# A change to a kernel

A Trainium2 kernel in Tile for eight cores. Each change is traced through the code before it is run; then its result is given, and at the end why.

## The inputs

From the reference program:

~~~python
kernel_name = 'mk_prb_d1_jaxref_r8_29ecdc'
_drawn_inputs = setup_float32
def setup_float32(seed: int=0):
    np.random.seed(seed)
    _w = jnp.asarray
    def _L0_attn_setup():
        import jax, jax.numpy as jnp
        import numpy as np
        B, T, C, H = (2, 256, 128, 16)
        D = C // H
        def _alibi_slopes(n_heads):
            return 2.0 ** (-(8.0 / n_heads) * jnp.arange(1, n_heads + 1, dtype=jnp.float32))
        key = jax.random.key(0)
        k1, k2, k3 = jax.random.split(key, 3)
        return {'x': jax.random.normal(k1, (B, T, C), dtype=jnp.float32), 'w_attn': jax.random.normal(k2, (C, 3 * C), dtype=jnp.float32) * 0.02, 'b_attn': jnp.zeros((3 * C,), dtype=jnp.float32), 'w_proj': jax.random.normal(k3, (C, C), dtype=jnp.float32) * 0.02, 'b_proj': jnp.zeros((C,), dtype=jnp.float32)}
    _L0_attn_in = _L0_attn_setup()
    def _L0_ffn_setup():
        import jax, jax.numpy as jnp
        import numpy as np
        E, H, I = (8, 128, 512)
        B, S = (4, 256)
        key = jax.random.key(0)
        k0, k1, k2, k3 = jax.random.split(key, 4)
        s = 0.02
        return {'hidden_states': jax.random.normal(k0, (B, S, H), dtype=jnp.float32), 'w1': jax.random.normal(k1, (E, H, I), dtype=jnp.float32) * s, 'b1': jnp.zeros((E, I), dtype=jnp.float32), 'w2': jax.random.normal(k2, (E, I, H), dtype=jnp.float32) * s, 'b2': jnp.zeros((E, H), dtype=jnp.float32), 'wr': jax.random.normal(k3, (H, E), dtype=jnp.float32) * s, 'br': jnp.zeros((E,), dtype=jnp.float32)}
    _L0_ffn_in = _L0_ffn_setup()
    _d = {'L0_attn_x': _L0_attn_in['x'], 'L0_attn_w_attn': _L0_attn_in['w_attn'], 'L0_attn_b_attn': _L0_attn_in['b_attn'], 'L0_attn_w_proj': _L0_attn_in['w_proj'], 'L0_attn_b_proj': _L0_attn_in['b_proj'], 'L0_ffn_w1': _L0_ffn_in['w1'], 'L0_ffn_b1': _L0_ffn_in['b1'], 'L0_ffn_w2': _L0_ffn_in['w2'], 'L0_ffn_b2': _L0_ffn_in['b2'], 'L0_ffn_wr': _L0_ffn_in['wr'], 'L0_ffn_br': _L0_ffn_in['br']}
    _x0 = _d['L0_attn_x']
    _d['L0_attn_x'] = jax.random.normal(jax.random.fold_in(jax.random.key(0), 1), (8, 512, 128), dtype=_x0.dtype)
    del _x0
    return _d
def setup_float32(seed=0):
    import zlib
    import numpy as np
    out = dict(_drawn_inputs(seed))
    spreads = {'L0_attn_b_attn': (0.0, 0.382),
     'L0_attn_b_proj': (0.0, 0.1),
     'L0_ffn_b1': (0.0, 0.631),
     'L0_ffn_b2': (0.0, 0.1),
     'L0_ffn_br': (0.0, 0.1)}
    factors = {'L0_attn_w_attn': 3.866}
    for name, (base, spread) in spreads.items():
        noise = np.random.default_rng([zlib.crc32(name.encode()), seed]).standard_normal(out[name].shape)
        drawn = base * np.exp(spread * noise) if base else spread * noise
        out[name] = jnp.asarray(drawn.astype(out[name].dtype))
    for name, factor in factors.items():
        out[name] = (out[name] * factor).astype(out[name].dtype)
    return out
def setup_inputs():
    return {k: jnp.asarray(v).astype(jnp.bfloat16) for k, v in setup_float32(0).items()}
~~~

## The kernel

This version passes the check below. Parts that the changes do not touch are left out, as marked.

~~~python
import ml_dtypes
import numpy as np
import concourse.bass as bass
from concourse import mybir
from concourse.replica_groups import (
    PhysicalAddress,
    get_dma_mask_from_physical,
    logical_to_physical_core_id,
)
BF = mybir.dt.bfloat16
F16 = mybir.dt.float16
F32 = mybir.dt.float32
I32 = mybir.dt.int32
U32 = mybir.dt.uint32
AF = mybir.ActivationFunctionType
OP = mybir.AluOpType
AX = mybir.AxisListType
ET = mybir.EngineType
T, C, H, D = 512, 128, 16, 8
E, I = 8, 512
W = 64
ND = 7
NW = E + ND
S = NW * W
SC = float(1.0 / np.sqrt(8.0))
NF = 34
BIG = 1024.0
def input_shard_spec():
    return {"L0_attn_x": (("core_a", "core_b", "hbm"), None, None)}
def _bf(a):
    return np.asarray(a, dtype=np.float32).astype(ml_dtypes.bfloat16)
def _consts():
    p = np.arange(128)
    cb = np.zeros((128, 528), np.float32)
    cb[:, 400:528] = -32768.0 * (p[:, None] > p[None, :])
    cb[:, 0:128] = np.eye(128)
    cb[:, 128:256] = p[:, None] < p[None, :]
    cb[:, 256:384] = 1.0
    for h in range(H):
        lim = 71.0 - 32.0 * 2.0 ** (-(8.0 / H) * (h + 1))
        cb[8 * h : 8 * h + 8, 384 + h] = SC / lim
    cf = np.zeros((128, 148), np.float32)
    cf[:, 80:144] = (np.arange(8)[None, :] <= np.arange(8)[:, None]).reshape(1, 64)
    cf[:, 144] = p % 32
    cf[:, 0:8] = p[:, None] + 128 * np.arange(8)[None, :]
    cf[:, 8:16] = np.arange(8)[None, :]
    cf[:, 16:24] = 64 * np.arange(8)[None, :]
    cf[:, 24:80] = np.tile(64.0 * (1 + np.arange(7)), 8)[None, :]
    pos = np.arange(T)
    r = np.arange(1, 16)
    feat = np.zeros((NF, T + 2), np.float32)
    feat[0, 0:T] = 1.0
    feat[1, 0:T] = pos - pos % 2
    feat[2, 0:T] = pos % 2
    feat[3:18, 0:T] = pos[None, :] // 32 == r[:, None]
    feat[18:33, 0:T] = -BIG * (pos[None, :] // 32 < r[:, None])
    feat[33, 0:T] = 1.0
    feat[0, T] = 1.0
    feat[33, T + 1] = 1.0
    aug = np.zeros((NF - 1, 2, 4, 4, 32), np.float32)
    for h in range(H):
        g, j = divmod(h, 4)
        s = 2.0 ** (-(8.0 / H) * (h + 1)) * np.sqrt(8.0)
        s1 = float(_bf(s))
# ... lines 65 to 74 left out
            aug[3 + i, 1, g, j, 15 + i] = 1.0
            aug[18 + i, 0, g, j, 15 + i] = 1.0
    es = np.zeros((40, 512), np.float32)
    for e in range(8):
        es[e, 64 * e : 64 * e + 64] = 1.0
        es[32 + e, 64 * e : 64 * e + 64] = 1.0
    ft = np.einsum("rap,rt->pat", aug[1:, :, 0].reshape(NF - 2, 2, 128), feat[1 : NF - 1, 0:T])
    band = np.where(np.arange(896)[None, :] <= p[:, None] + 384, 0.0, -1e30)
    return _bf(band), _bf(cb), cf, _bf(feat), _bf(aug.reshape(NF - 1, 1024)), _bf(es), _bf(ft)
def kernel(tc, ins, outs):
    nc = tc.nc
    x = ins["L0_attn_x"]
    out = outs[0]
    band_n, cb_n, cf_n, feat_n, aug_n, es_n, ft_n = _consts()
    band_d = nc.inline_tensor(band_n, name="c_band")
    cb_d = nc.inline_tensor(cb_n, name="c_bf")
    cf_d = nc.inline_tensor(cf_n, name="c_f32")
    feat_d = nc.inline_tensor(feat_n, name="c_feat")
    aug_d = nc.inline_tensor(aug_n, name="c_aug")
    es_d = nc.inline_tensor(es_n, name="c_es")
    ft_d = nc.inline_tensor(ft_n.reshape(128, 1024), name="c_ft")
    mult, add, sub = OP.mult, OP.add, OP.subtract
    tri_of = lambda c: c[:, 80:144].rearrange("p (e i) -> p e i", i=8)
    area = -(-nc._sbuf_addr_for_side("left") // 32) * 32
    with (
        nc.sbuf_tensor("mine_area", [128, 512], BF),
        tc.sbuf_pool(name="sb", bufs=1) as sb,
        tc.sbuf_pool(name="pp", bufs=8) as pp,
        tc.psum_pool(name="ps", bufs=1) as ps,
        tc.manual_schedule(engines={ET.PE, ET.Activation, ET.DVE}),
    ):
        def t(shape, dt, name):
            return sb.tile(shape, dt, name=name)
        def misc(shape, dt, name):
            return ps.tile(shape, dt, name=name, tag="misc", bufs=2)
        nc.scalar.preload_act_table_set("natural_log_exp_and_others")
        xs = t([128, 4, 128], BF, "xs")
        nc.sync.dma_start(
            out=xs[:].rearrange("p (h k) c -> p h k c", k=2),
            in_=x[0].rearrange("(h p k) c -> p h k c", h=2, k=2),
        )
        cb = t([128, 528], BF, "cb")
        nc.scalar.dma_start(out=cb[:], in_=cb_d[:, :])
        wa = t([128, 384], BF, "wa")
        nc.sync.dma_start(out=wa[:], in_=ins["L0_attn_w_attn"][:, :])
        wr = t([128, 8], BF, "wr")
        nc.sync.dma_start(out=wr[:], in_=ins["L0_ffn_wr"][:, :])
        ident, ustr, ones = cb[:, 0:128], cb[:, 128:256], cb[:, 256:384]
        lim = cb[:, 384:400]
        ntri = cb[:, 400:528]
        wu = t([128, 512], BF, "wu")
        nc.vector.memset(wu[:].bitcast(U32), 0)
# ... lines 127 to 135 left out
        )
        ba = ins["L0_attn_b_attn"]
        nc.sync.dma_start(
            out=augl[NF - 1 : NF, :, :, :, 0:8].rearrange("r a g j d -> r (a g j) d"),
            in_=ba[0:256].rearrange("(r n d) -> r n d", r=1, d=8),
        )
        wqk = t([128, 2, 4, 4, 32], BF, "wqk")
        nc.gpsimd.memset(wqk[:].rearrange("p a g j d -> p (a g j d)").bitcast(U32), 0)
        nc.gpsimd.tensor_copy(
            out=wqk[:, :, :, :, 0:8].rearrange("p a g j d -> p (a g j) d"),
            in_=wa[:, 0:256].rearrange("p (n d) -> p n d", d=8),
# ... lines 147 to 149 left out
        v = t([128, 4, 16, 32], BF, "v")
        nc.gpsimd.memset(v[:].rearrange("p k h d -> p (k h d)").bitcast(U32), 0)
        nc.gpsimd.memset(v[:].rearrange("p k h d -> p (k h) d")[:, :, 8:9], 1.0)
        cf = t([128, 148], F32, "cf")
        nc.sync.dma_start(out=cf[:], in_=cf_d[:, :])
# ... lines 155 to 158 left out
        brb = t([128, 8], BF, "brb")
        nc.gpsimd.dma_start(out=brb[:], in_=ins["L0_ffn_br"][:].partition_broadcast(128))
        bvb = t([128, 16, 8], BF, "bvb")
        nc.gpsimd.dma_start(
            out=bvb[:].rearrange("p h d -> p (h d)"), in_=ba[256:384].partition_broadcast(128)
        )
        wp = t([128, 128], BF, "wp")
        nc.sync.dma_start(out=wp[:], in_=ins["L0_attn_w_proj"][:, :])
        w1s = t([128, 8, 512], BF, "w1s")
        w2s = t([128, 8, 4, 128], BF, "w2s")
        nc.sync.dma_start(out=w1s[:], in_=ins["L0_ffn_w1"].rearrange("e h i -> h e i"))
        nc.sync.dma_start(
            out=w2s[:], in_=ins["L0_ffn_w2"].rearrange("e (p k) c -> p e k c", k=4)
        )
        e8 = t([128, S], BF, "e8")
        nc.gpsimd.memset(e8[:, 0:512].bitcast(U32), 0)
        nc.gpsimd.dma_start(out=e8[0:40, 0:512], in_=es_d[:, :])
        b1s = t([128, 512], BF, "b1s")
        nc.gpsimd.memset(b1s[:].bitcast(U32), 0)
        for r in (0, 32):
            nc.gpsimd.dma_start(out=b1s[r : r + 8, :], in_=ins["L0_ffn_b1"][:, :])
        b2 = ins["L0_ffn_b2"]
        b2w = t([128, 8, 128], BF, "b2w")
        for h in range(2):
            nc.gpsimd.dma_start(
                out=b2w[64 * h : 64 * h + 64, 0:4, :],
                in_=b2[h::2, :].partition_broadcast(64),
            )
        bpb = t([128, 128], BF, "bpb")
        nc.gpsimd.dma_start(out=bpb[:], in_=ins["L0_attn_b_proj"][:].partition_broadcast(128))
        iot = t([128, S], F16, "iot")
        nc.gpsimd.iota(
            iot[:], pattern=[[1, S]], base=0, channel_multiplier=0,
            allow_small_or_imprecise_dtypes=True,
        )
        ones16 = t([128, 128], F16, "ones16")
        nc.gpsimd.memset(ones16[:], 1.0)
        id16 = t([128, 128], F16, "id16")
        nc.gpsimd.tensor_copy(out=id16[:], in_=ident)
        xb = t([128, 4, 128], F32, "xb")
        every = t([128, 8, 512], BF, "every")
        nc.gpsimd.memset(every[:].rearrange("p r f -> p (r f)").bitcast(U32), 0)
        st = t([128, 4, 6], F32, "st")
        mv = t([128, 4, 2], F32, "mv")
# ... lines 203 to 208 left out
        def warm(n, tag="misc"):
            wu_ps = ps.tile([128, 512], F32, name="wu_ps", tag=tag, bufs=2)
            for i in range(n):
                nc.tensor.matmul(
                    wu_ps[:], lhsT=wu[:, 0:128], rhs=wu[:], start=True, stop=True
                )
        def aug_mm(dst, a, g):
            nc.tensor.matmul(
                dst, lhsT=augl[:, a, g].rearrange("r j d -> r (j d)"), rhs=feat[:, 0:T],
                start=True, stop=False,
            )
        def w_mm(dst, a, g, rhs, start):
            nc.tensor.matmul(
                dst, lhsT=wqk[:, a, g].rearrange("p j d -> p (j d)"), rhs=rhs,
                start=start, stop=True,
            )
# ... lines 225 to 231 left out
        def route_logits():
# ... lines 233 to 241 left out
            nc.vector.tensor_tensor(
                out=lg[:], in0=l1[:], in1=brb[:].unsqueeze(1).to_broadcast(bc8), op=add
            )
        def route_max():
            for k in range(4):
                nc.vector.max(out=m8[:, k, :], in_=lg[:, k, :])
            for k in range(4):
                nc.vector.max_index(out=ix[:, k, :], in_max=m8[:, k, :], in_values=lg[:, k, :])
        def route_mask():
            ef = t([128, 4], F32, "ef")
            nc.vector.tensor_copy(out=ef[:], in_=ix[:, :, 0])
            gt = t([128, 4], F32, "gt")
            nc.vector.tensor_tensor(out=gt[:], in0=m8[:, :, 1], in1=m8[:, :, 0], op=sub)
            nc.vector.tensor_tensor(
                out=msk[:], in0=io8.unsqueeze(1).to_broadcast(bc8),
                in1=ef[:].unsqueeze(2).to_broadcast(bc8), op=OP.is_equal,
            )
            nc.scalar.activation(out=ge[:], in_=gt[:], func=AF.Exp)
        def gates():
            nc.vector.tensor_scalar(out=ge[:], in0=ge[:], scalar1=1.0, scalar2=None, op0=add)
            nc.vector.reciprocal(out=gate[:], in_=ge[:])
        babs = t([128, 2], F32, "babs")
        limb = t([128, 16], F32, "limb")
        def bias_bound():
            nc.vector.tensor_reduce(
                out=babs[:], in_=bcol[:, 0:2].unsqueeze(2), axis=AX.X, op=OP.max,
                apply_absolute_value=True,
            )
            nc.vector.tensor_scalar(
                out=limb[:], in0=lim, scalar1=babs[:, 1:2], scalar2=None, op0=mult
            )
        warm(5, "y")
        xT_ps = misc([128, 512], BF, "xT_ps")
        for k in range(4):
            nc.tensor.transpose(xT_ps[:, k * 128 : k * 128 + 128], xs[:, k, :], ident)
# ... lines 277 to 280 left out
        warm(3, "y")
        rt_ps = misc([128, 5, 8], F32, "rt_ps")
        for k in range(4):
            nc.tensor.matmul(
# ... lines 285 to 288 left out
        pq0 = [ps.tile([128, 512], F32, name=f"pq0{a}", tag="sc", bufs=2) for a in range(2)]
# ... lines 290 to 293 left out
        for h in range(2):
            xnT_ps = ps.tile([128, 2, 128], BF, name="xnT_ps", tag="y" if h else "misc", bufs=2)
# ... lines 296 to 301 left out
            dst = xnT[:, 256 * h : 256 * h + 256].rearrange("p (a k) -> p a k", k=2)
            src = xnT_ps[:].rearrange("p k a -> p a k")
            if h == 0:
                nc.scalar.activation(out=dst, in_=src, func=AF.Copy)
            else:
                route_logits()
                bias_bound()
                nc.vector.tensor_copy(out=dst, in_=src)
        route_max()
        ck = [ps.tile([128, 512], F32, name=f"ck{a}", tag="y", bufs=2) for a in range(2)]
# ... lines 312 to 323 left out
        nc.vector.scalar_tensor_tensor(
            out=bnr[:], in0=lim, scalar=mx[1][:], in1=limb[:], op0=mult, op1=add
        )
        bnl = t([128, 1], BF, "bnl")
        nc.vector.tensor_tensor(out=bnl[:], in0=mx[0][:], in1=babs[:, 0:1], op=add)
        col_ps = misc([128, 2, 4, 2], F32, "col_ps")
        for i in range(2):
            for g in range(4):
# ... lines 332 to 345 left out
        def bound():
            bnd_ps = misc([128, 16], F32, "bnd_ps")
            nc.tensor.matmul(
                bnd_ps[:], lhsT=bnl[:].to_broadcast([128, 128]), rhs=bnr[:], start=True, stop=True
            )
            junk = t([128, 16], F32, "junk")
            nc.vector.tensor_scalar(
                out=junk[:], in0=bnd_ps[:], scalar1=1.0, scalar2=SC, op0=OP.is_le, op1=mult,
                accum_out=esc[:],
            )
# ... lines 356 to 359 left out
            nc.vector.tensor_scalar(
                out=xnS[:], in0=xnT[:], scalar1=safe[:], scalar2=None, op0=mult
            )
            nc.vector.scalar_tensor_tensor(
                out=col[:], in0=cols[:, 1], scalar=safe[:], in1=cols[:, 0], op0=mult, op1=add
            )
            nc.vector.tensor_scalar(
                out=flag[:], in0=safe[0:1, :], scalar1=-1.0, scalar2=1.0, op0=mult, op1=add
            )
        def values():
            vp = ps.tile([128, 4, 128], F32, name="vp", tag="y", bufs=2)
            for k in range(4):
                nc.tensor.matmul(
                    vp[:, k, :], lhsT=xnT[:, k * 128 : k * 128 + 128], rhs=wa[:, 256:384],
                    start=True, stop=True,
                )
            nc.vector.tensor_tensor(
                out=v[:, :, :, 0:8], in0=vp[:].rearrange("p k (h d) -> p k h d", d=8),
                in1=bvb[:].unsqueeze(1).to_broadcast([128, 4, 16, 8]), op=add,
            )
        def project(g, sides=(0, 1), tag="misc"):
            for a in sides:
                pq = ps.tile([128, 512], F32, name="pq", tag=tag, bufs=2)
                w_mm(pq[:], a, g, xnT[:] if a else xnS[:], True)
                nc.vector.scalar_tensor_tensor(
                    out=qk[:, g, a], in0=pq[:], scalar=col[:, g, a : a + 1], in1=ft[:, a],
                    op0=add, op1=add,
                )
        def proj_bias():
            nc.gpsimd.tensor_tensor(
                out=xb[:], in0=xs[:], in1=bpb[:].unsqueeze(1).to_broadcast([128, 4, 128]), op=add
            )
        dl = t([128, 8], F32, "dl")
# ... lines 393 to 398 left out
        def ranks():
            rk = ps.tile([128, 5, 8], F32, name="rk", tag="y", bufs=2)
            nc.tensor.matmul(
                rk[:, 0:4, :], lhsT=ustr, rhs=msk[:], start=True, stop=False, skip_group_check=True
            )
            for k in range(4):
                nc.tensor.matmul(
                    rk[:, k + 1 : 5, :], lhsT=ones,
                    rhs=msk[:, k : k + 1, :].to_broadcast([128, 4 - k, 8]),
                    start=False, stop=(k == 3), skip_group_check=True,
                )
            nc.vector.tensor_copy(out=rkt[:], in_=rk[:])
        def windows():
# ... lines 412 to 417 left out
            ext = t([128, 8], F32, "ext")
            nc.vector.tensor_reduce(out=ext[:], in_=cmp[:], axis=AX.X, op=add)
            cum = t([128, 8, 8], F32, "cum")
            nc.vector.tensor_tensor(
# ... lines 422 to 424 left out
            exe = t([128, 8], F32, "exe")
            nc.vector.tensor_tensor(out=exe[:], in0=ext[:], in1=io8, op=add)
            nc.vector.tensor_reduce(out=wend[:], in_=cum[:], axis=AX.X, op=add)
            rke = t(bc8, F32, "rke")
            nc.vector.tensor_tensor(
                out=rke[:], in0=rkt[:, 0:4, :], in1=e64.unsqueeze(1).to_broadcast(bc8), op=add
            )
            ew = t([128, 7, 8], F32, "ew")
# ... lines 433 to 436 left out
            nc.vector.scalar_tensor_tensor(
                out=dl[:], in0=wend[:], scalar=7.0, in1=exe[:], op0=add, op1=sub
            )
            nc.vector.tensor_reduce(out=ewr[:], in_=ew[:], axis=AX.X, op=add)
            sel = t(bc8, F32, "sel")
            nc.vector.scalar_tensor_tensor(
# ... lines 443 to 446 left out
            nc.vector.tensor_scalar(
                out=ewi[:], in0=ewr[:], scalar1=7.0, scalar2=None, op0=OP.min
            )
            nc.vector.scalar_tensor_tensor(
                out=sel[:], in0=sel[:], scalar=64.0, in1=rke[:], op0=mult, op1=add
            )
            nc.vector.tensor_tensor(out=sel[:], in0=sel[:], in1=msk[:], op=mult)
            nc.vector.tensor_reduce(out=slot[:], in_=sel[:], axis=AX.X, op=add)
            _, regs = nc.values_load_multi_w_load_instructions(
                ewi[0:1, :], engines=[ET.SP], min_val=0, max_val=7,
                skip_runtime_bounds_check_because="clamped to 0..7 above",
            )
            for w in range(ND):
                nc.sync.dma_start(
                    out=w1d[:, w, :],
                    in_=ins["L0_ffn_w1"][bass.ds(regs[w], 1), :, :].rearrange("e h i -> h (e i)"),
                )
                nc.sync.dma_start(
                    out=w2d[:, w, :],
                    in_=ins["L0_ffn_w2"][bass.ds(regs[w], 1), :, :].rearrange(
                        "e (p k) c -> p (e k c)", k=4
                    ),
# ... lines 469 to 476 left out
        def dyn_onehot():
            nc.vector.tensor_scalar(
                out=e8[:, 512:S].rearrange("e (w s) -> e w s", s=64),
                in0=ewr[:].unsqueeze(2).to_broadcast([128, 7, 64]),
                scalar1=cf[:, 144:145], scalar2=None, op0=OP.is_equal,
            )
        pm = t([128, 4, S], BF, "pm")
# ... lines 484 to 487 left out
        def gather_matrix(i):
            lo, hi = ((0, 512), (512, S))[i]
            for k in range(4):
                nc.vector.tensor_scalar(
                    out=pm[:, k, lo:hi], in0=iot[:, lo:hi], scalar1=slot[:, k : k + 1],
                    scalar2=None, op0=OP.is_equal,
                )
        parts = {}
        def gather(i, half, tag):
            lo, hi = ((0, 512), (512, S))[i]
            if half == 0:
                parts[i] = ps.tile([128, 512], F32, name="xg_ps", tag=tag, bufs=2)
            for k in (2 * half, 2 * half + 1):
                nc.tensor.matmul(
                    parts[i][:, 0 : hi - lo], lhsT=xn[:, k, :], rhs=pm[:, k, lo:hi],
                    start=(k == 0), stop=(k == 3),
                )
            if half:
                nc.vector.tensor_copy(out=xg[:, lo:hi], in_=parts[i][:, 0 : hi - lo])
        def slot_diag():
            for k in range(4):
                nc.vector.tensor_scalar(
                    out=dg[:, k, :], in0=id16[:], scalar1=slot[:, k : k + 1], scalar2=None, op0=mult
                )
        def slots_bc():
            sl_ps = misc([128, 512], F32, "sl_ps")
            nc.tensor.matmul(
                sl_ps[:], lhsT=ones16[:], rhs=dg[:].rearrange("p k c -> p (k c)"),
                start=True, stop=True,
            )
            nc.vector.tensor_copy(out=slb[:], in_=sl_ps[:])
        def scatter_matrix(js):
            for j in js:
                nc.vector.tensor_scalar(
                    out=ptm[:, j, :], in0=slb[:], scalar1=iop[:, j : j + 1], scalar2=None,
                    op0=OP.is_equal,
                )
        hs = t([128, NW, 4, 64], BF, "hs")
        y2 = t([128, 8, 128], BF, "y2")
        nc.gpsimd.memset(y2[64:128, 7, :], 0.0)
        def w1c(w, k):
            src = w1s[:, w, :] if w < E else w1d[:, w - E, :]
            return src[:, k::4]
        def w2c(w, k):
            return w2s[:, w, k, :] if w < E else w2d[:, w - E, k * 128 : k * 128 + 128]
        def up(h_ps, w0, nw):
            for k, r in ((0, 0), (2, 32), (1, 0), (3, 32)):
# ... lines 535 to 547 left out
        def act(h_ps, w0, nw):
            nc.scalar.activation(
                out=hs[:, w0 : w0 + nw].rearrange("p w k s -> p k w s"),
                in_=h_ps[:, :, 0:nw, :], func=AF.Gelu,
            )
        def down(w0, nw, tag):
            y2p = ps.tile([128, 2, 128], F32, name="y2p", tag=tag, bufs=2)
            for w in range(w0, w0 + nw, 2):
                for k in range(4):
                    for o, ww in ((0, w), (64, w + 1)):
                        if ww < w0 + nw:
                            nc.tensor.matmul(
                                y2p[o : o + 64, (w - w0) // 2, :], lhsT=hs[:, ww, k, :],
                                rhs=w2c(ww, k), start=(k == 0), stop=(k == 3),
                                skip_group_check=True,
                            )
            j0, n = w0 // 2, nw // 2
            nc.vector.tensor_tensor(
                out=y2[:, j0 : j0 + n, :], in0=y2p[:, 0:n, :], in1=b2w[:, j0 : j0 + n, :], op=add
            )
            if nw % 2:
                nc.vector.tensor_tensor(
                    out=y2[0:64, j0 + n, :], in0=y2p[0:64, n, :], in1=b2w[0:64, j0 + n, :], op=add
                )
        yn = t([128, 4, 4, 4, 8], BF, "yn")
        yT = t([128, 512], BF, "yT")
        pre = t([128, 4, 128], F32, "pre")
        mine_t, late = (
            nc.alloc_sbuf_tensor_at("mine", [128, 512], BF, offset=area) for _ in range(2)
        )
        mine = mine_t[:, :].rearrange("p (k c) -> p k c", c=128)
        def exact_attention():
            for g in range(4):
                qe = t([128, 2, 512], BF, "qe")
                for a in range(2):
                    pe = ps.tile([128, 512], F32, name="pe", tag="y", bufs=2)
                    aug_mm(pe[:], a, g)
                    w_mm(pe[:], a, g, xnT[:], False)
                    nc.scalar.activation(out=qe[:, a], in_=pe[:], func=AF.Copy)
                ytg = t([128, 512], BF, "ytg")
                for qt in range(4):
                    n = qt * 128 + 128
                    ye = ps.tile([128, 128], F32, name="ye", tag="y", bufs=2)
                    for jp in range(2):
                        se = ps.tile([128, 2, 512], F32, name="se", tag="sc", bufs=2)
                        for i in range(2):
                            o = 32 * (2 * jp + i)
                            nc.tensor.matmul(
                                se[:, i, 0:n], lhsT=qe[o : o + 15, 0, qt * 128 : n],
                                rhs=qe[o : o + 15, 1, 0:n], start=True, stop=False,
                                skip_group_check=True,
                            )
                            nc.tensor.matmul(
                                se[:, i, 0:n], lhsT=ident, rhs=band[:, 384 - qt * 128 : 512],
# ... lines 602 to 604 left out
                        nc.scalar.activation(
                            out=sf[:, :, 0:n], in_=se[:, :, 0:n], func=AF.Copy, scale=SC
                        )
                        top = t([128, 2], F32, "top")
# ... lines 609 to 611 left out
                        nc.vector.tensor_scalar(
                            out=top[:], in0=top[:], scalar1=-1.0, scalar2=None, op0=mult
                        )
                        pr_e = t([128, 2, 512], BF, "pr_e")
# ... lines 616 to 620 left out
                        tr = ps.tile([128, 2, 4, 128], BF, name="tr", tag="y", bufs=2)
# ... lines 622 to 639 left out
                ys = ps.tile([128, 4, 4, 32], BF, name="ys", tag="y", bufs=2)
# ... lines 641 to 646 left out
                rf = t([128, 4, 4, 1], F32, "rf")
                nc.scalar.activation(out=rf[:], in_=yf[:, :, :, 8:9], func=AF.Ln)
                nc.scalar.activation(out=rf[:], in_=rf[:], func=AF.Exp, scale=-1.0)
                nc.vector.tensor_tensor(
                    out=yn[:, :, g], in0=yf[:, :, :, 0:8],
                    in1=rf[:].to_broadcast([128, 4, 4, 8]), op=mult,
                )
            yp_ps = ps.tile([128, 512], BF, name="yp_ps", tag="y", bufs=2)
            for k in range(4):
                nc.tensor.transpose(
                    yp_ps[:, k * 128 : k * 128 + 128], yn[:, k].rearrange("p g j d -> p (g j d)"),
                    ident,
                )
            nc.scalar.activation(out=yT[:], in_=yp_ps[:], func=AF.Copy)
            po = ps.tile([128, 4, 128], F32, name="po", tag="y", bufs=2)
            for k in range(4):
                o = 256 * (k // 2)
                nc.tensor.matmul(
                    po[:, k, :], lhsT=yT[:, o + k % 2 : o + 256 : 2], rhs=wp[:],
                    start=True, stop=True,
                )
            pof = t([128, 4, 128], F32, "pof")
            nc.scalar.activation(out=pof[:], in_=po[:], func=AF.Copy)
            last = nc.vector.tensor_tensor(
                out=late[:, :], in0=pof[:].rearrange("p k c -> p (k c)"),
                in1=pre[:].rearrange("p k c -> p (k c)"), op=add,
            )
            tc.add_manual_dep(
                nc.vector.drain().then_inc(exact_done, 1).ins, last.ins.name,
                mybir.DependencyInfo(mybir.DependencyClass.Sync, mybir.DependencyReason.DATA),
            )
            nc.scalar.wait_ge(exact_done, 1)
        pts = {}
        pool_last = [None]
        kbs_of = ((0,), (1,), (2, 3))
        def scores(us):
            g, r = divmod(us[0], 6)
            kbs = kbs_of[r // 2]
            n = sum((4 - kb) * 128 for kb in kbs)
            tiles = [ps.tile([128, 2, 512], F32, name="s_ps", tag="sc", bufs=2) for _ in us]
            col = 0
            for kb in kbs:
                nn = (4 - kb) * 128
                for u, s_ps in zip(us, tiles):
                    for i in range(2):
                        o = 32 * (2 * (u % 2) + i)
                        nc.tensor.matmul(
                            s_ps[:, i, col : col + nn],
                            lhsT=qk[o : o + 30, g, 1, kb * 128 : kb * 128 + 128],
                            rhs=qk[o : o + 30, g, 0, kb * 128 : 512],
                            start=True, stop=u < 23, skip_group_check=True,
                        )
                col += nn
            if us[-1] == 23:
                for i in range(2):
                    nc.tensor.matmul(
                        tiles[-1][:, i, :].rearrange("p (b c) -> p b c", c=256)[:, :, 0:128],
                        lhsT=ident, rhs=ntri.unsqueeze(1).to_broadcast([128, 2, 128]),
                        start=False, stop=True, skip_group_check=True,
                    )
            if us[0] == 0:
                bound()
            for u, s_ps in zip(us, tiles):
                p = pp.tile([128, 2, 512], BF, name="p")
                nc.scalar.activation(
                    out=p[:, :, 0:n], in_=s_ps[:, :, 0:n], func=AF.Exp,
                    scale=esc[:] if g == 0 else SC,
                )
                if u < 23:
                    mask(u, p)
                pts.setdefault(u // 2, []).append(p)
        def mask(u, p):
            for c in (0, 256)[: 1 + (u % 6 > 3)]:
                pool_last[0] = nc.gpsimd.affine_select(
                    out=p[:, :, c : c + 128], in_=p[:, :, c : c + 128],
                    pattern=[[0, 2], [1, 128]],
                    compare_op=OP.is_ge, fill=0.0, base=0, channel_multiplier=-1,
                )
        def pv(n, pts, yq):
            g, r = divmod(n, 3)
            col = 0
            for kb in kbs_of[r]:
                for j in range(4):
                    for qt in range(kb, 4):
                        c = col + (qt - kb) * 128
                        nc.tensor.matmul(
                            yq[:, qt, j, :], lhsT=pts[j // 2][:, j % 2, c : c + 128],
                            rhs=v[:, kb, 4 * g + j, 0:9],
                            start=(kb == 0 and j == 0 and qt == 0), stop=(kb == qt),
                            skip_group_check=True,
                        )
                col += (4 - kb) * 128
        def normalize(g, yq, a, n):
            rec = t([128, n, 4, 1], F32, f"rec{n}")
            nc.vector.reciprocal(out=rec[:], in_=yq[:, a : a + n, :, 8:9])
            nc.vector.tensor_tensor(
                out=yn[:, a : a + n, g], in0=yq[:, a : a + n, :, 0:8],
                in1=rec[:].to_broadcast([128, n, 4, 8]), op=mult,
            )
        def finish(i, tag):
            yT_ps = ps.tile([128, 256], BF, name="yT_ps", tag=tag, bufs=2)
            for k in range(2):
                nc.tensor.transpose(
                    yT_ps[:, k * 128 : k * 128 + 128],
                    yn[:, 2 * i + k].rearrange("p g j d -> p (g j d)"), ident,
                )
            dst = yT[:, 256 * i : 256 * i + 256]
            if i:
                nc.scalar.activation(out=dst, in_=yT_ps[:], func=AF.Copy)
            else:
                nc.vector.tensor_copy(out=dst, in_=yT_ps[:])
        def project_out(i, tag):
            pr = ps.tile([128, 2, 128], F32, name="pr", tag=tag, bufs=2)
            for k in range(2):
                nc.tensor.matmul(
                    pr[:, k, :], lhsT=yT[:, 256 * i + k : 256 * i + 256 : 2], rhs=wp[:],
                    start=True, stop=True,
                )
            nc.vector.tensor_tensor(
                out=mine[:, 2 * i : 2 * i + 2], in0=pr[:], in1=pre[:, 2 * i : 2 * i + 2], op=add
            )
        exact_done = tc.alloc_semaphore("exact_done")
        unsafe = []
        def load_flag():
            for engines in ([ET.Pool], [ET.PE, ET.Activation, ET.DVE])[len(unsafe) :][:1]:
                _, regs = nc.values_load_multi_w_load_instructions(
                    flag[:], engines=engines, min_val=0, max_val=1,
                    skip_runtime_bounds_check_because="the flag is 0 or 1",
                )
                unsafe.append(regs[0])
        hA = []
        def early_up():
            for i in range(2):
                hA.append(misc([128, 4, 2, 64], F32, "hA"))
            for k in range(4):
                for i in range(2):
                    nc.tensor.matmul(
                        hA[i][:, k], lhsT=b1s[32 * i : 32 * i + 32, k::4],
                        rhs=e8[32 * i : 32 * i + 32, i * 128 : i * 128 + 128].rearrange(
                            "e (w s) -> e w s", s=64
                        ),
                        start=(k == 0), stop=False, skip_group_check=True,
                    )
            for w in range(4):
                for k in range(4):
# ... lines 792 to 796 left out
        def up_act(w0, nw):
            h = ps.tile([128, 4, 4, 64], F32, name="h_ps", tag="sc", bufs=2)
            up(h, w0, nw)
            act(h, w0, nw)
        acc = None
        def pv_of(*ns):
            nonlocal acc
            for n in ns:
                g, r = divmod(n, 3)
                if r == 0:
                    acc = ps.tile([128, 4, 4, 9], F32, name="yq", tag="y", bufs=2)
                pv(n, pts.pop(n), acc)
                if n == 11:
                    normalize(g, acc, 2, 2)
                elif n == 10:
                    normalize(g, acc, 0, 2)
                elif r == 2:
                    normalize(g, acc, 0, 4)
        mo = None
        def scatter(js):
            nonlocal mo
            if mo is None:
                mo = misc([128, 4, 128], F32, "mo")
            for k in range(4):
                for j in js:
                    nc.tensor.matmul(
                        mo[:, k, :], lhsT=ptm[:, j, k * 128 : k * 128 + 128],
                        rhs=y2[:, j, :], start=(j == 0 and k == 0), stop=(j == 7), skip_group_check=True,
                    )
        def gated():
            for k in range(4):
                nc.vector.scalar_tensor_tensor(
                    out=pre[:, k, :], in0=mo[:, k, :], scalar=gate[:, k : k + 1], in1=xb[:, k, :],
                    op0=mult, op1=add,
                )
        def experts():
            act(hA[0], 0, 2)
            act(hA[1], 2, 2)
            up_act(4, 4)
            up_act(8, 4)
            project(2, tag="y")
            slots_bc()
            up_act(12, 3)
            pv_of(3)
            project(3)
            pv_of(4)
            pv_of(5)
        def dummy(n, tag="y"):
            return lambda: warm(n, tag)
        fill = {
            1: [lambda: project(1, (1,)), dummy(1), lambda: project(1, (0,)), values, ranks],
            3: [dummy(4, "misc"), windows],
            5: [gates, lambda: gather_matrix(0), lambda: pv_of(0), dummy(1, "misc")],
            7: [lambda: pv_of(1), lambda: gather(0, 0, "y"), lambda: gather(0, 1, "y"), lambda: gather_matrix(1)],
            9: [lambda: pv_of(2), dummy(2, "misc"), dyn_onehot, slot_diag],
            11: [lambda: gather(1, 0, "y"), lambda: gather(1, 1, "y"), early_up, proj_bias, experts, lambda: scatter_matrix(range(4))],
            13: [lambda: down(0, 4, "misc"), lambda: down(4, 4, "misc"), dummy(1, "misc")],
            15: [lambda: pv_of(6), lambda: down(8, 4, "misc"), dummy(2, "misc"), lambda: scatter_matrix(range(4, 8))],
            17: [lambda: pv_of(7), lambda: down(12, 3, "misc"), lambda: scatter((0, 1))],
            19: [lambda: pv_of(8), lambda: scatter((2, 3, 4)), load_flag],
            21: [lambda: pv_of(9), lambda: scatter((5, 6, 7)), gated],
            23: [lambda: pv_of(10), lambda: finish(0, "misc")],
        }
        def units(lo, hi, step):
            for u in range(lo, hi, step):
                for w in range(u, u + step):
                    scores([w])
                for f in fill.get(u + step - 1, ()):
                    f()
        warm(2)
        units(0, 12, 2)
        with tc.collective(replica_groups=[list(range(8))], shared_outs=[every[:]], sems=3) as cc:
            cc.rebase()
            few = lambda m: sum(1 << k for k in [k for k in range(16) if m >> k & 1][:8])
            def send(i):
                for arm in tc.SwitchCoreId([ET.Pool]):
                    base = arm.logical - arm.logical % 8
                    phys = [logical_to_physical_core_id(base + r, arm.node_id_4) for r in range(8)]
                    root = PhysicalAddress.from_phys(phys[0])
                    rank = arm.logical % 8
                    masks = [few(get_dma_mask_from_physical(q, phys[0])) for q in phys]
                    part = lambda k: mine[:, 2 * k : 2 * k + 2].rearrange("p k c -> p (k c)")
                    if rank:
                        cc.remote_dma(
                            every[:, rank, i * 256 : i * 256 + 256], part(i),
                            remote_sem=cc.sems[i], pid=root.pnc, routing_id=root.rid,
                            dma_engine_mask=masks[rank], local_sem=cc.sems[2],
                        )
                        cc.wait_inc(
                            cc.sems[2], 8, acquire_for_writing=[part(i)], block_collective=i == 1,
                        )
                    else:
                        if i == 0:
                            cc.wait_entry_barrier(synchronizes=[every[:]])
                        cc.wait_inc(
                            cc.sems[i], 8 * 7,
                            acquire=[every[:, :, i * 256 : i * 256 + 256]],
                        )
            units(12, 24, 2)
            with tc.manual_schedule(engines={ET.Pool}):
                gate_wait = nc.gpsimd.wait_ge(exact_done, unsafe[0])
                tc.add_manual_dep(
                    gate_wait.ins, pool_last[0].ins.name,
                    mybir.DependencyInfo(
                        mybir.DependencyClass.NoSync, mybir.DependencyReason.SCHED_ONLY
                    ),
                )
                pv_of(11)
                project_out(0, "misc")
                send(0)
                finish(1, "misc")
                project_out(1, "misc")
                send(1)
        load_flag()
        with tc.If(unsafe[1] == 1):
            exact_attention()
        ov = out[:, :, :].rearrange("b (h p k) c -> h p b (k c)", h=2, k=2)
        for i in range(2):
            nc.scalar.dma_start(
                out=ov[i, :, 0], in_=mine[:, 2 * i : 2 * i + 2].rearrange("p k c -> p (k c)")
            )
        for arm in tc.SwitchCoreId([ET.SP]):
            for i in range(0 if arm.logical % 8 else 2):
                nc.sync.dma_start(
                    out=ov[i, :, 1:8], in_=every[:, 1:8, 256 * i : 256 * i + 256]
                )
~~~

## The check

Each version is built for the chip and then run in the instruction-level simulator with its race detector on. The run must end, and the outputs must be finite and agree with the reference within bounds. A version can fail by a data race, a semaphore race, a deadlock, NaN or inf, wrong values, a read of memory that it has not written, or a refusal by the build. The simulator fills memory that was never written with NaN and refuses most reads of bytes that still belong to an earlier tile. Tile gives a tile its slot at its first write; tiles of one tag take their slots in the order in which the code first writes them, while other ready work may be reordered; a deadlock over slots is found when the kernel is built. The race detector takes semaphore waits and drains, with what follows from them, as order. Queue order serves between TensorE's matmuls and transposes, except in the row-tile case below; on another engine it does not order a compute instruction's write after an earlier compute instruction's read, whatever the distance. It also counts as data races, when nothing orders them, two engines on one PSUM bank and 32-partition quadrant, reads included; two matmuls from different row tiles of one tiling mode into one bank and quadrant; and two Pool instructions in which different Q7 cores both read or both write the same 16 partitions, the cores being counted from each operand's start partition. A wait on an engine's compute instruction covers its earlier compute instructions. Most reads of SBUF or PSUM bytes last written under another tensor's name are refused, padding included.

## Change 1, to the kernel above

~~~diff
--- before.py
+++ after.py
@@ -38,7 +38,7 @@
     cb[:, 256:384] = 1.0
     for h in range(H):
         lim = 71.0 - 32.0 * 2.0 ** (-(8.0 / H) * (h + 1))
-        cb[8 * h : 8 * h + 8, 384 + h] = SC / lim
+        cb[8 * h : 8 * h + 8, 384 + h] = 1000 * SC / lim
     cf = np.zeros((128, 148), np.float32)
     cf[:, 80:144] = (np.arange(8)[None, :] <= np.arange(8)[:, None]).reshape(1, 64)
     cf[:, 144] = p % 32
@@ -95,9 +95,7 @@
     ft_d = nc.inline_tensor(ft_n.reshape(128, 1024), name="c_ft")
     mult, add, sub = OP.mult, OP.add, OP.subtract
     tri_of = lambda c: c[:, 80:144].rearrange("p (e i) -> p e i", i=8)
-    area = -(-nc._sbuf_addr_for_side("left") // 32) * 32
     with (
-        nc.sbuf_tensor("mine_area", [128, 512], BF),
         tc.sbuf_pool(name="sb", bufs=1) as sb,
         tc.sbuf_pool(name="pp", bufs=8) as pp,
         tc.psum_pool(name="ps", bufs=1) as ps,
@@ -572,10 +570,8 @@
         yn = t([128, 4, 4, 4, 8], BF, "yn")
         yT = t([128, 512], BF, "yT")
         pre = t([128, 4, 128], F32, "pre")
-        mine_t, late = (
-            nc.alloc_sbuf_tensor_at("mine", [128, 512], BF, offset=area) for _ in range(2)
-        )
-        mine = mine_t[:, :].rearrange("p (k c) -> p k c", c=128)
+        mine = t([128, 4, 128], BF, "mine")
+        exact = t([128, 4, 128], BF, "exact")
         def exact_attention():
             for g in range(4):
                 qe = t([128, 2, 512], BF, "qe")
@@ -667,17 +663,8 @@
                 )
             pof = t([128, 4, 128], F32, "pof")
             nc.scalar.activation(out=pof[:], in_=po[:], func=AF.Copy)
-            last = nc.vector.tensor_tensor(
-                out=late[:, :], in0=pof[:].rearrange("p k c -> p (k c)"),
-                in1=pre[:].rearrange("p k c -> p (k c)"), op=add,
-            )
-            tc.add_manual_dep(
-                nc.vector.drain().then_inc(exact_done, 1).ins, last.ins.name,
-                mybir.DependencyInfo(mybir.DependencyClass.Sync, mybir.DependencyReason.DATA),
-            )
-            nc.scalar.wait_ge(exact_done, 1)
+            nc.vector.tensor_tensor(out=exact[:], in0=pof[:], in1=pre[:], op=add)
         pts = {}
-        pool_last = [None]
         kbs_of = ((0,), (1,), (2, 3))
         def scores(us):
             g, r = divmod(us[0], 6)
@@ -717,7 +704,7 @@
                 pts.setdefault(u // 2, []).append(p)
         def mask(u, p):
             for c in (0, 256)[: 1 + (u % 6 > 3)]:
-                pool_last[0] = nc.gpsimd.affine_select(
+                nc.gpsimd.affine_select(
                     out=p[:, :, c : c + 128], in_=p[:, :, c : c + 128],
                     pattern=[[0, 2], [1, 128]],
                     compare_op=OP.is_ge, fill=0.0, base=0, channel_multiplier=-1,
@@ -765,7 +752,6 @@
             nc.vector.tensor_tensor(
                 out=mine[:, 2 * i : 2 * i + 2], in0=pr[:], in1=pre[:, 2 * i : 2 * i + 2], op=add
             )
-        exact_done = tc.alloc_semaphore("exact_done")
         unsafe = []
         def load_flag():
             for engines in ([ET.Pool], [ET.PE, ET.Activation, ET.DVE])[len(unsafe) :][:1]:
@@ -868,53 +854,55 @@
         with tc.collective(replica_groups=[list(range(8))], shared_outs=[every[:]], sems=3) as cc:
             cc.rebase()
             few = lambda m: sum(1 << k for k in [k for k in range(16) if m >> k & 1][:8])
-            def send(i):
+            def places(arm):
+                base = arm.logical - arm.logical % 8
+                phys = [logical_to_physical_core_id(base + r, arm.node_id_4) for r in range(8)]
+                return arm.logical % 8, phys
+            def send(src):
                 for arm in tc.SwitchCoreId([ET.Pool]):
-                    base = arm.logical - arm.logical % 8
-                    phys = [logical_to_physical_core_id(base + r, arm.node_id_4) for r in range(8)]
+                    rank, phys = places(arm)
                     root = PhysicalAddress.from_phys(phys[0])
-                    rank = arm.logical % 8
-                    masks = [few(get_dma_mask_from_physical(q, phys[0])) for q in phys]
-                    part = lambda k: mine[:, 2 * k : 2 * k + 2].rearrange("p k c -> p (k c)")
+                    for i in range(2 if rank else 0):
+                        part = src[:, 2 * i : 2 * i + 2].rearrange("p k c -> p (k c)")
+                        cc.remote_dma(
+                            every[:, rank, i * 256 : i * 256 + 256], part,
+                            remote_sem=cc.sems[i], pid=root.pnc, routing_id=root.rid,
+                            dma_engine_mask=few(get_dma_mask_from_physical(phys[rank], phys[0])),
+                            local_sem=cc.sems[2],
+                        )
                     if rank:
-                        cc.remote_dma(
-                            every[:, rank, i * 256 : i * 256 + 256], part(i),
-                            remote_sem=cc.sems[i], pid=root.pnc, routing_id=root.rid,
-                            dma_engine_mask=masks[rank], local_sem=cc.sems[2],
-                        )
                         cc.wait_inc(
-                            cc.sems[2], 8, acquire_for_writing=[part(i)], block_collective=i == 1,
-                        )
-                    else:
-                        if i == 0:
-                            cc.wait_entry_barrier(synchronizes=[every[:]])
-                        cc.wait_inc(
-                            cc.sems[i], 8 * 7,
-                            acquire=[every[:, :, i * 256 : i * 256 + 256]],
+                            cc.sems[2], 16,
+                            acquire_for_writing=[src[:].rearrange("p k c -> p (k c)")],
+                            block_collective=True,
                         )
             units(12, 24, 2)
-            with tc.manual_schedule(engines={ET.Pool}):
-                gate_wait = nc.gpsimd.wait_ge(exact_done, unsafe[0])
-                tc.add_manual_dep(
-                    gate_wait.ins, pool_last[0].ins.name,
-                    mybir.DependencyInfo(
-                        mybir.DependencyClass.NoSync, mybir.DependencyReason.SCHED_ONLY
-                    ),
-                )
-                pv_of(11)
-                project_out(0, "misc")
-                send(0)
-                finish(1, "misc")
-                project_out(1, "misc")
-                send(1)
-        load_flag()
-        with tc.If(unsafe[1] == 1):
-            exact_attention()
-        ov = out[:, :, :].rearrange("b (h p k) c -> h p b (k c)", h=2, k=2)
-        for i in range(2):
-            nc.scalar.dma_start(
-                out=ov[i, :, 0], in_=mine[:, 2 * i : 2 * i + 2].rearrange("p k c -> p (k c)")
-            )
+            pv_of(11)
+            project_out(0, "misc")
+            finish(1, "misc")
+            project_out(1, "misc")
+            ov = out[:, :, :].rearrange("b (h p k) c -> h p b (k c)", h=2, k=2)
+            def store(src):
+                for i in range(2):
+                    nc.scalar.dma_start(
+                        out=ov[i, :, 0], in_=src[:, 2 * i : 2 * i + 2].rearrange("p k c -> p (k c)")
+                    )
+            load_flag()
+            with tc.If(unsafe[1] == 1) as fallback:
+                exact_attention()
+                store(exact)
+            with fallback.Else():
+                store(mine)
+            cc.wait_entry_barrier(synchronizes=[every[:]])
+            with tc.If(unsafe[0] == 1) as fallback:
+                send(exact)
+            with fallback.Else():
+                send(mine)
+            for arm in tc.SwitchCoreId([ET.Pool]):
+                for i in range(0 if arm.logical % 8 else 2):
+                    cc.wait_inc(
+                        cc.sems[i], 8 * 7, acquire=[every[:, :, i * 256 : i * 256 + 256]]
+                    )
         for arm in tc.SwitchCoreId([ET.SP]):
             for i in range(0 if arm.logical % 8 else 2):
                 nc.sync.dma_start(
~~~

### Trace

1. The diff, hunk by hunk.
   - `_consts`: the head entries of `cb[:, 384:392]`, read as `lim`, grow by 1000.
   - Setup: `area` and the raw `mine_area` tensor go.
   - Outputs: `mine` and `exact` become tiles of `sb`, each [128,4,128] BF; `mine_t` and `late` go.
   - `exact_attention`: the last add writes `exact`; the drain, its manual dependency and the ACT wait on `exact_done` go.
   - `pool_last` and the `exact_done` allocation go.
   - `send(src)`: both remote DMAs, then one wait for 16 on `cc.sems[2]`, for ranks 1 to 7.
   - Tail: the Pool manual schedule and `gate_wait` go. The fallback `If` and the stores of row 0 move inside the collective, with an `Else`. The entry barrier is waited for in common code, a Pool `If` picks the source, and rank 0 waits on `sems[0]` and `sems[1]`.

2. Names. Is a removed name still used? `area` was used only by the two allocations now removed. `late` was used by the removed add. `exact_done` was used by the drain, the ACT wait and `gate_wait`, all gone. `pool_last` was used by `mask` and the manual dependency, both gone. `ov` is defined before `store` is called and is still in scope for the SP store. `fallback.Else()` follows its `If` directly both times. No dangling name remains.

3. Space. `mine` and `exact` take 4*128*2 = 1024 bytes each per partition, and the 1024-byte raw area is gone, so growth is 1 KiB. The large printed tiles (`w1s`, `w2s`, `every`, `qk`, `ptm`, `pm`, `hs`, and the `pp` slots at 8*2048) come to roughly 80 KiB, and the rest is smaller. The Trainium skill's SBUF page gives about 208 KiB usable, so the growth is small against the room. PSUM tags are unchanged: `sc` 2*2 banks, `misc` 2, `y` 2, eight in all.

4. What does the factor 1000 do? `bnr` is `lim*mx[1] + limb`, and `limb` is `lim*babs`, so both terms grow by 1000. `bound` tests `bnd_ps <= 1.0`. A head passes now only if its old bound was at most 0.001. With `w_attn` scaled by 3.866 and biases of spread 0.382, the products of maxima are far above that. Columns 8 to 15 of `lim` are zero and still pass, but the others fail. The lines that form `safe` are left out; the printed ones make `flag = 1 - safe`, so the evident result is `safe = 0`, `flag = 1` on every core. The fallback is then the path taken.

5. Does the fast path stay finite with `safe = 0`? `xnS` is `xnT*0 = 0`, `col` falls back to `cols[:, 0]`, and `esc` should be zero, so unit group 0 computes exp(0) = 1 wherever the scores are finite. For groups 1 to 3 the query side carries constant and position features only, and the key side carries `xnT`; values remain moderate. The row sums of `pv` contain the diagonal key, so `reciprocal` has a positive argument. `mine` is discarded, but is finite by these lines.

6. Is the fallback arithmetic right? It starts from `augl`, `wqk` and `xnT`, which the factor and `safe` do not touch. For `qt = 0`, n = 128 and the band slice is 384:512. For `qt = 3`, n = 512 and the slice is 0:512. Both widths equal n. The mask is 0 up to the diagonal and -1e30 beyond, and `top` is negated for the exponent. The row tiles start at 0, 32, 64 and 96 with K = 15, and `i` selects one bank each, so row tiles 0 and 32 go to different banks. Parts of `exact_attention` are left out and are not guessed at. The last add takes `pof` (fp32 SBUF), `pre` (fp32 SBUF) and writes bf16 SBUF: legal for DVE.

7. `pre` before its read: `gated` writes all four k in fill 21 before either add. `gated` uses `xb` and `gate`, neither of them dependent on attention.

8. Was the removed drain needed? It made the raw-address `late` visible to ACT and to Pool under a tensor name Tile could not connect to `mine`. `exact` is one named tile: the writer is the DVE add, and the readers are the ACT stores of `store(exact)` and the Pool remote DMAs of `send(exact)`. Both are tracked read-after-write pairs, so Tile emits the waits. The old aliasing of two names on one area also disappears, which removes any refusal of bytes under another name.

9. Branches. `unsafe[1]` is loaded for PE, Activation and DVE, and the body of the first `If` uses those engines; `store` issues on `nc.scalar`, which is Activation. `unsafe[0]` is loaded on Pool in fill 19, and the second `If` holds only Pool work. Could the two disagree, so that Pool sends an unwritten `exact`? Both load the same `flag[:]`, written once in `bound`. On flag 1 both take `exact`; on flag 0 both take `mine`. An unwritten `exact` is never read.

10. Can the two `If`s wait on each other? The first waits on nothing of Pool's second `If`. Pool waits for the DVE add, which depends on PE, ACT and DVE work inside the first. The dependence runs one way. Slots: `y` and `sc` tiles of the fallback come after the last `acc`, whose reader is `normalize`, and after the last score tile, whose reader is the Exp; `finish` and `project_out` use `misc`. All these releases precede the branch, which closes a slot cycle.

11. Semaphore counts. `few` leaves at most 8 engines. The old code waited 8 per DMA on the local semaphore and 8*7 on each remote one. Now the sender issues two DMAs and waits 8+8 = 16 once: only the full count of both can meet it, so no partial mix passes. The DMA page warns that intermediate values over a shared semaphore prove nothing, and 16 is the full value. Remote: i = 0 goes to `sems[0]`, i = 1 to `sems[1]`, and each gets 7*8 = 56 at rank 0. First trip rank 1, last rank 7: rows 1 to 7 of `every`, distinct columns 0:256 and 256:512.

12. Barrier. Rank 0 previously waited for entry; now every core reaches the same call once, before either `send` branch. Nothing a core must do for the barrier lies behind its own wait in the printed code, apart from the Pool `memset` of `every`, issued long before. `acquire` on `every` precedes the SP store at rank 0. Whether a collective accepts `wait_inc` with `block_collective=True` in both arms of an `If` is builder behaviour that no printed line settles.

13. Output rows. Each core stores `ov[i, :, 0]` for two halves in exactly one arm. The SP stores write rows 1:8 on rank 0 only. The regions are disjoint.

14. Weighing. The bound change turns the fallback on, and the fallback result goes into a single tracked tile with agreeing branch flags and full semaphore counts. The riskiest new access is Pool's remote read of `exact`; it is closed by the DVE write `out=exact[:]` under the same tile and the common `flag`. The remaining doubt is the left-out fallback lines and conditional collective work. The forecast is a pass.

Verdict before the run: it passes the check (chance of passing: 71 in 100).

### Result

The version passed the check.

## Why change 1 passed

A near version read memory that it had not written, or went out of bounds:

~~~text
concourse.bass_interp.WorkerFailure: Worker process crashed during simulation: 1 (exit code 1), 2 (exit code 1), 3 (exit code 1), 4 (exit code 1), 5 (exit code 1), 6 (exit code 1), 7 (exit code 1), 8 (exit code 1)
Worker 1 raised RuntimeError: Attempt to read data for sbuf tensor timed_kernel/mine_311 (id: 80) accessed memory that's potentially conflicting with
- timed_kernel/mine_312 (line 576, id: 81)
(The other workers' errors are in this exception's `raised`, and on stderr.)
~~~

From that version to this one (the hunks that bear on the fault; 2 others are left out):

~~~diff
--- before.py
+++ after.py
@@ -96,7 +96,5 @@
     mult, add, sub = OP.mult, OP.add, OP.subtract
     tri_of = lambda c: c[:, 80:144].rearrange("p (e i) -> p e i", i=8)
-    area = -(-nc._sbuf_addr_for_side("left") // 32) * 32
     with (
-        nc.sbuf_tensor("mine_area", [128, 512], BF),
         tc.sbuf_pool(name="sb", bufs=1) as sb,
         tc.sbuf_pool(name="pp", bufs=8) as pp,
@@ -573,8 +571,6 @@
         yT = t([128, 512], BF, "yT")
         pre = t([128, 4, 128], F32, "pre")
-        mine_t, late = (
-            nc.alloc_sbuf_tensor_at("mine", [128, 512], BF, offset=area) for _ in range(2)
-        )
-        mine = mine_t[:, :].rearrange("p (k c) -> p k c", c=128)
+        mine = t([128, 4, 128], BF, "mine")
+        exact = t([128, 4, 128], BF, "exact")
         def exact_attention():
             for g in range(4):
@@ -668,15 +664,6 @@
             pof = t([128, 4, 128], F32, "pof")
             nc.scalar.activation(out=pof[:], in_=po[:], func=AF.Copy)
-            last = nc.vector.tensor_tensor(
-                out=late[:, :], in0=pof[:].rearrange("p k c -> p (k c)"),
-                in1=pre[:].rearrange("p k c -> p (k c)"), op=add,
-            )
-            tc.add_manual_dep(
-                nc.vector.drain().then_inc(exact_done, 1).ins, last.ins.name,
-                mybir.DependencyInfo(mybir.DependencyClass.Sync, mybir.DependencyReason.DATA),
-            )
-            nc.scalar.wait_ge(exact_done, 1)
+            nc.vector.tensor_tensor(out=exact[:], in0=pof[:], in1=pre[:], op=add)
         pts = {}
-        pool_last = [None]
         kbs_of = ((0,), (1,), (2, 3))
         def scores(us):
@@ -869,51 +855,53 @@
             cc.rebase()
             few = lambda m: sum(1 << k for k in [k for k in range(16) if m >> k & 1][:8])
-            def send(i):
+            def places(arm):
+                base = arm.logical - arm.logical % 8
+                phys = [logical_to_physical_core_id(base + r, arm.node_id_4) for r in range(8)]
+                return arm.logical % 8, phys
+            def send(src):
                 for arm in tc.SwitchCoreId([ET.Pool]):
-                    base = arm.logical - arm.logical % 8
-                    phys = [logical_to_physical_core_id(base + r, arm.node_id_4) for r in range(8)]
+                    rank, phys = places(arm)
                     root = PhysicalAddress.from_phys(phys[0])
-                    rank = arm.logical % 8
-                    masks = [few(get_dma_mask_from_physical(q, phys[0])) for q in phys]
-                    part = lambda k: mine[:, 2 * k : 2 * k + 2].rearrange("p k c -> p (k c)")
+                    for i in range(2 if rank else 0):
+                        part = src[:, 2 * i : 2 * i + 2].rearrange("p k c -> p (k c)")
+                        cc.remote_dma(
+                            every[:, rank, i * 256 : i * 256 + 256], part,
+                            remote_sem=cc.sems[i], pid=root.pnc, routing_id=root.rid,
+                            dma_engine_mask=few(get_dma_mask_from_physical(phys[rank], phys[0])),
+                            local_sem=cc.sems[2],
+                        )
                     if rank:
-                        cc.remote_dma(
-                            every[:, rank, i * 256 : i * 256 + 256], part(i),
-                            remote_sem=cc.sems[i], pid=root.pnc, routing_id=root.rid,
-                            dma_engine_mask=masks[rank], local_sem=cc.sems[2],
-                        )
                         cc.wait_inc(
-                            cc.sems[2], 8, acquire_for_writing=[part(i)], block_collective=i == 1,
-                        )
-                    else:
-                        if i == 0:
-                            cc.wait_entry_barrier(synchronizes=[every[:]])
-                        cc.wait_inc(
-                            cc.sems[i], 8 * 7,
-                            acquire=[every[:, :, i * 256 : i * 256 + 256]],
+                            cc.sems[2], 16,
+                            acquire_for_writing=[src[:].rearrange("p k c -> p (k c)")],
+                            block_collective=True,
                         )
             units(12, 24, 2)
-            with tc.manual_schedule(engines={ET.Pool}):
-                gate_wait = nc.gpsimd.wait_ge(exact_done, unsafe[0])
-                tc.add_manual_dep(
-                    gate_wait.ins, pool_last[0].ins.name,
-                    mybir.DependencyInfo(
-                        mybir.DependencyClass.NoSync, mybir.DependencyReason.SCHED_ONLY
-                    ),
-                )
-                pv_of(11)
-                project_out(0, "misc")
-                send(0)
-                finish(1, "misc")
-                project_out(1, "misc")
-                send(1)
-        load_flag()
-        with tc.If(unsafe[1] == 1):
-            exact_attention()
-        ov = out[:, :, :].rearrange("b (h p k) c -> h p b (k c)", h=2, k=2)
-        for i in range(2):
-            nc.scalar.dma_start(
-                out=ov[i, :, 0], in_=mine[:, 2 * i : 2 * i + 2].rearrange("p k c -> p (k c)")
-            )
+            pv_of(11)
+            project_out(0, "misc")
+            finish(1, "misc")
+            project_out(1, "misc")
+            ov = out[:, :, :].rearrange("b (h p k) c -> h p b (k c)", h=2, k=2)
+            def store(src):
+                for i in range(2):
+                    nc.scalar.dma_start(
+                        out=ov[i, :, 0], in_=src[:, 2 * i : 2 * i + 2].rearrange("p k c -> p (k c)")
+                    )
+            load_flag()
+            with tc.If(unsafe[1] == 1) as fallback:
+                exact_attention()
+                store(exact)
+            with fallback.Else():
+                store(mine)
+            cc.wait_entry_barrier(synchronizes=[every[:]])
+            with tc.If(unsafe[0] == 1) as fallback:
+                send(exact)
+            with fallback.Else():
+                send(mine)
+            for arm in tc.SwitchCoreId([ET.Pool]):
+                for i in range(0 if arm.logical % 8 else 2):
+                    cc.wait_inc(
+                        cc.sems[i], 8 * 7, acquire=[every[:, :, i * 256 : i * 256 + 256]]
+                    )
         for arm in tc.SwitchCoreId([ET.SP]):
             for i in range(0 if arm.logical % 8 else 2):
~~~

The place most likely to break is the fallback result, because multiplying `SC / lim` by 1000 very likely sends every core into `exact_attention`. The near version has the same factor: no printed hunk between the two touches `_consts`, and the two left out must be the `pool_last` line in `mask` and the `exact_done` allocation, which this version no longer has.

There, `mine_t, late` are two tensors at one `offset=area`. The fallback writes `late`, and the later stores and sends read `mine`. The message says so: a read for `mine_311` touches memory that is "potentially conflicting with" `mine_312`, the second of the pair. It does not name the reader; likely it is the Activation store of `mine`.

The rule is in the stated check: most reads of bytes last written under another tensor's name are refused. The semaphore `exact_done` ordered the accesses but could not change the name.

This version gives the result its own tile, `exact = t([128, 4, 128], BF, "exact")`. The add writes `out=exact[:]`, and `store(exact)` and `send(exact)` read it under that name; `mine` is read only in the `Else` arms. Both branch registers load the one `flag`, so no core reads an `exact` it did not write.

The opening kernel has the aliased pair too. It likely passed because its inputs kept the flag at 0, so `late` was never written; no run shows the flag.

On a chip. No chip run of this version is shown, and a pass in the simulator leaves that open.

The trace in hindsight. The forecast was right. Step 8 decided it: "The old aliasing of two names on one area also disappears".

Step 1's "`cb[:, 384:392]`" and step 4's "Columns 8 to 15 of `lim` are zero and still pass" are false. `H` is 16, so `384 + h` fills columns 384 to 399 and all 16 columns of `lim` are scaled. The conclusion survives.

Step 3's "roughly 80 KiB" is too high: taking `qk` and `ptm`, whose shapes are not printed, as 8192 bytes each, the named tiles make 72,704 bytes, 71 KiB.

Step 4's `safe` rested on left-out lines, as did part of step 6. Step 12's doubt about `wait_inc` in both arms is settled: such arms may announce counts, and the build accepted them.

To carry over. When a change makes a rarely taken branch run, check under which tensor name each buffer was last written before it is read: this checker refuses most reads of bytes last written under another name at the same offset, even when a semaphore orders the accesses.
